# A change to a kernel

A Trainium2 kernel in raw Bass. Each change is traced through the code before it is run; then its result is given, and at the end why.

## The inputs

The reference program's inputs, by name, type and shape:

~~~text
x: float32 [12500, 128]
src: int32 [412500]
dst: int32 [412500]
edge_attr_32: float32 [412500, 32]
edge_weight: float32 [412500]
L0_gnn_w_in: float32 [128, 64]
L0_gnn_b_in: float32 [64]
L0_gnn_w_f1: float32 [32, 64]
L0_gnn_b_f1: float32 [64]
L0_gnn_w_f2: float32 [64, 64]
L0_gnn_b_f2: float32 [64]
L0_gnn_w_o1: float32 [64, 128]
L0_gnn_b_o1: float32 [128]
L0_gnn_w_o2: float32 [128, 128]
L0_gnn_b_o2: float32 [128]
L1_gnn_W: float32 [128, 128]
L1_gnn_b: float32 [128]
L1_gnn_gamma: float32 [128]
L1_gnn_beta: float32 [128]
~~~

## The kernel

This version passes the check below. Parts that the changes do not touch are left out, as marked.

~~~python
from contextlib import ExitStack
import concourse.bass as bass
from concourse import mybir
F32 = mybir.dt.float32
BF16 = mybir.dt.bfloat16
I32 = mybir.dt.int32
U32 = mybir.dt.uint32
ALU = mybir.AluOpType
ACT = mybir.ActivationFunctionType
AX = mybir.AxisListType
P = 128
N, E = 12500, 412500
D, F, R = 128, 64, 32
J = 8
GE = J * P
G = -(-E // GE)
SEEN = G * GE - E
GC = -(-G // P)
GPAD = 416
PAD_NODE = N
TRASH = N + 1
NT = 99 * P
K = 4
NP, NC = 125, 100
B = 4
NB = NC // B
BW = B * NP
LN_EPS = BN_EPS = 1e-5
ZERO_COLS = 1056
ZEROED = 48
WORK = 11808
def ready(g, depth):
    return g + 1 + depth
def free(g):
    return g + 1
def over(eng, n, body):
    with eng.Fori(0, n // 2) as i:
        body(2 * i, 0, i)
        body(2 * i + 1, 1, i)
    if n % 2:
        body(n - 1, 0, n // 2)
def pipelined(eng, n, first, step, last):
    first(0, 0, 0)
    with eng.Fori(0, n // 2) as i:
        step(2 * i, 0, i)
        step(2 * i + 1, 1, i)
    last(n - 1, 0, n // 2)
INPUTS = {"x": "x", "src": "src", "dst": "dst", "edge_attr": "edge_attr_32", "edge_weight": "edge_weight",
# ... lines 49 to 52 left out
class Memory:
    def __init__(self, nc, ctx):
        def sb(name, shape, dt=F32):
            return ctx.enter_context(nc.sbuf_tensor(name, shape, dt))
        self.h_tab = nc.dram_tensor("h_tab", [NT, F], F32)
        self.h_parts = nc.dram_tensor("h_parts", [NT, 3 * F], BF16)
        self.y_tab = nc.dram_tensor("y_tab", [NT, D], F32)
        self.agg_tab = [nc.dram_tensor(f"agg_tab{k}", [NT, F], F32) for k in range(K)]
        self.out_tab = [nc.dram_tensor(f"out_tab{k}", [NT, D], F32) for k in range(K)]
        self.src_hl = nc.dram_tensor("src_hl", [GC * P, 2, GE], BF16)
        self.dst_hl = nc.dram_tensor("dst_hl", [GC * P, 2, GE], BF16)
        self.deg_tab = nc.dram_tensor("deg_tab", [2, NT], F32)
        self.dinv_tab = nc.dram_tensor("dinv_tab", [N], F32)
# ... lines 66 to 79 left out
        self.winid = sb("winid", [P, GC * P])
        self.flag_i = sb("flag_i", [1, 1], I32)
        self.zeros = sb("zeros", [P, ZERO_COLS])
        self.w_in_s = sb("w_in_s", [D, F])
# ... lines 84 to 97 left out
        self.ps = ctx.enter_context(nc.psum_tensor("ps", [P, 8, 512], F32))
        self.xs_flat = self.xs.rearrange("p c d -> p (c d)")
        self.agg_added = [ctx.enter_context(nc.semaphore(f"agg_added{k}")) for k in range(K)]
        self.out_added = [ctx.enter_context(nc.semaphore(f"out_added{k}")) for k in range(K)]
def zero_table(eng, table, width, zeros, done):
    flat = table.rearrange("(p r) d -> p (r d)", p=P)
    per = NT * width // P // 3
    for t in range(3):
        n = per // ZERO_COLS
        eng.dma_start(flat[:, t * per:(t + 1) * per].rearrange("p (n c) -> p n c", n=n),
                      zeros[:, :].unsqueeze(1).to_broadcast([P, n, ZERO_COLS])).then_inc(done, 16)
def setup(nc, m, io):
# ... lines 110 to 127 left out
    spans = work[0:1, 5700:5700 + P]
    flag_f = work[0:1, 5900:5901]
    psT = [ps[:, 0, 0:BW], ps[:, 1, 0:BW]]
    psH = [ps[0:NP, 2, 0:B * F], ps[0:NP, 3, 0:B * F]]
# ... lines 132 to 134 left out
    with ExitStack() as ctx:
        def sem(name):
            return ctx.enter_context(nc.semaphore(name))
# ... lines 138 to 142 left out
        s_lim, s_limT, s_bc = sem("limits"), sem("limits_turned"), sem("bases_out")
        s_sp, s_fl, s_trash = sem("span_row"), sem("flag_steps"), sem("trash_set")
        s_xT, s_xTc, s_h, s_hb = sem("x_turned"), sem("xT_copied"), sem("h_made"), sem("h_biased")
        s_hst, s_hpad = [sem("h_stored0"), sem("h_stored1")], sem("h_pad_stored")
# ... lines 147 to 153 left out
        NW = 13
# ... lines 155 to 173 left out
            def store(q, s, turn):
                sp.wait_ge(s_split, 4 * q + 4)
                sp.dma_start(h_rows[:, bass.ds(q * (B * F), B * F)], hb[s]).then_inc(s_hst[s], 16)
                sp.dma_start(hp_rows[:, bass.ds(q * (B * 3 * F), B * 3 * F)],
                             hp[s].rearrange("p t n f -> p (t n f)")).then_inc(s_hst[s], 16)
            def load_x(q, s):
                sp.dma_start(xb[s], x_rows[:, bass.ds(q * (B * D), B * D)]).then_inc(s_xb[s], 16)
            def store_and_load(q, s, turn):
                store(q, s, turn)
                load_x(q + 2, s)
# ... lines 184 to 217 left out
            def copy(q, s, turn):
                act.wait_ge(s_xT, ready(q, 0))
                act.wait_ge(s_h, free(q))
                nc.scalar.copy(xT[s], psT[s]).then_inc(s_xTc, 1)
# ... lines 222 to 226 left out
        def _(pool):
# ... lines 228 to 241 left out
            for k in range(K):
                pool.wait_ge(m.agg_added[k], ZEROED)
        @block.tensor
        def _(pe):
# ... lines 246 to 272 left out
                for t in range(B):
                    tr = pe.transpose(psT[s][:, NP * t:NP * t + NP], xb[s][:, D * t:D * t + D],
                                      m.ident[0:NP, 0:NP])
                tr.then_inc(s_xT, 1)
                pe.wait_ge(s_xTc, ready(q, 2))
                pe.wait_ge(s_hb, free(q))
                for t in range(B):
                    mm = pe.matmul(psH[s][:, F * t:F * t + F], xT[s][:, NP * t:NP * t + NP], m.w_in_s[:, :],
                                   start=True, stop=True)
                mm.then_inc(s_h, 1)
            over(pe, NB, turn)
        @block.vector
        def _(dve):
            nc.vector.memset(m.w1_s[:, :, :], 0.0)
            nc.vector.memset(m.w2_s[:, :], 0.0)
            nc.vector.memset(m.zeros[:, :], 0.0).then_inc(s_const, 1)
            nc.vector.memset(ig["src"][:, (GC - 1) * GE:GC * GE], PAD_NODE).then_inc(s_pad, 1)
            nc.vector.memset(ig["dst"][:, (GC - 1) * GE:GC * GE], PAD_NODE).then_inc(s_pad, 1)
            nc.vector.memset(m.half[:, :], 0.5)
            nc.vector.memset(m.ones3[:, :], 1.0)
            nc.vector.memset(m.ones[:, :], 1.0).then_inc(s_const, 1)
            nc.vector.memset(m.split[:, :], 1.0).then_inc(s_const, 1)
            dve.wait_ge(s_const, 3)
            nc.vector.memset(m.split[0:1, :], float(P)).then_inc(s_const, 1)
            for a, name in enumerate(("src", "dst")):
                dve.wait_ge(s_idx[name], 48)
                nc.vector.tensor_copy(fg[name], ig[name]).then_inc(s_fg, 1)
            dve.wait_ge(s_fg, 2)
            v = fg["dst"].rearrange("p (c e) -> p c e", c=GC)
            nc.vector.tensor_reduce(lim[:, 0:GC], v, AX.X, ALU.min).then_inc(s_lim, 1)
            nc.vector.tensor_reduce(lim[:, GC:2 * GC], v, AX.X, ALU.max).then_inc(s_lim, 1)
            dve.wait_ge(s_lim, 2)
            nc.vector.tensor_tensor(lim[:, 2 * GC:3 * GC], lim[:, GC:2 * GC], lim[:, 0:GC],
                                    ALU.subtract).then_inc(s_lim, 1)
            dve.wait_ge(s_lim, 3)
            nc.vector.tensor_reduce(lim[:, 3 * GC:3 * GC + 1], lim[:, 2 * GC:3 * GC], AX.X, ALU.max).then_inc(s_lim, 1)
            n = 0
            for name in ("src", "dst"):
                o = cols[name].rearrange("p (g j) -> p j g", j=J)
                for c in range(GC):
                    ng = P if (c + 1) * P <= GPAD else GPAD - c * P
                    for jh in range(2):
                        dve.wait_ge(s_cols, n + 1)
                        nc.vector.tensor_copy(o[:, 4 * jh:4 * jh + 4, c * P:c * P + ng],
                                              psC[n % 2].rearrange("p (j g) -> p j g", j=4)[:, :, 0:ng]).then_inc(s_colsdone, 1)
                        n += 1
            dve.wait_ge(s_pool, 6)
            dve.wait_ge(s_colsdone, n)
            nc.vector.tensor_scalar(m.srcT[:, :], m.srcF[:, :], m.trash[:, 0:1], None, ALU.subtract).then_inc(s_srcT, 1)
            for n in range(2 * GC):
                name, c = ("src", "dst")[n // GC], n % GC
                piece = ig[name][:, c * GE:(c + 1) * GE]
                if n >= 1:
                    dve.wait_ge(s_hl, n)
                nc.vector.tensor_scalar(hi_i, piece, 7, None, ALU.logical_shift_right).then_inc(s_int, 1)
                nc.vector.tensor_scalar(lo_i, piece, P - 1, None, ALU.bitwise_and).then_inc(s_int, 1)
                dve.wait_ge(s_int, 2 * n + 2)
                if n >= 2:
                    dve.wait_ge(s_hlst[n % 2], 16 * (n // 2))
                nc.vector.tensor_copy(hl[n % 2][:, 0, :], hi_i)
                nc.vector.tensor_copy(hl[n % 2][:, 1, :], lo_i).then_inc(s_hl, 1)
            dve.wait_ge(s_limT, 2)
            nc.vector.tensor_copy(m.base_bc[:, :], psM).then_inc(s_bc, 1)
            nc.vector.tensor_copy(m.base_i[:, :], psM[0:1, :]).then_inc(s_bc, 1)
            nc.vector.tensor_scalar(work[:, 5950:5951], m.trash[:, 0:1], float(TRASH), None, ALU.subtract).then_inc(s_bc, 1)
            dve.wait_ge(s_bc, 3)
            nc.vector.tensor_scalar(m.winid[:, :], m.base_bc[:, :], work[:, 5950:5951], None, ALU.add).then_inc(s_bc, 1)
            nc.vector.tensor_reduce(flag_f, psS[0:1, 0:P], AX.X, ALU.max).then_inc(s_fl, 1)
            dve.wait_ge(s_fl, 1)
            nc.vector.tensor_scalar(m.flag_i[:, :], flag_f, float(P), None, ALU.is_lt).then_inc(s_fl, 1)
            dve.wait_ge(s_b2in, 16)
            nc.vector.tensor_copy(b2_high, b2_f).then_inc(s_b2, 1)
            dve.wait_ge(s_b2, 1)
            nc.vector.tensor_tensor(b2_rest, b2_f, b2_high, ALU.subtract).then_inc(s_b2, 1)
            nc.vector.tensor_scalar(b2_row, b2_high, m.ident[0:3, 0:1], None, ALU.mult).then_inc(s_b2, 1)
            dve.wait_ge(s_b2, 3)
            nc.vector.tensor_copy(b2_mid, b2_rest).then_inc(s_b2, 1)
            dve.wait_ge(s_b2, 4)
            nc.vector.tensor_tensor(b2_low, b2_rest, b2_mid, ALU.subtract).then_inc(s_b2, 1)
            nc.vector.scalar_tensor_tensor(b2_row, b2_mid, m.ident[0:3, 1:2], b2_row, ALU.mult, ALU.add).then_inc(s_b2, 1)
            dve.wait_ge(s_b2, 6)
            for j in range(J):
                nc.vector.scalar_tensor_tensor(m.b2_s[:, F * j:F * j + F], b2_low, m.ident[0:3, 2:3], b2_row,
                                               ALU.mult, ALU.add).then_inc(s_b2, 1)
            dve.sem_inc(s_hb, 2)
            dve.sem_inc(s_hst[0], 32)
            dve.sem_inc(s_hst[1], 32)
            dve.wait_ge(s_hl, 2 * GC)
            def bias(q, s, turn):
                dve.wait_ge(s_h, ready(q, 2))
                dve.wait_ge(s_hst[s], 32 * turn + 32)
                nc.vector.tensor_tensor(hb[s].rearrange("p (t f) -> p t f", t=B),
                                        psH[s].rearrange("p (t f) -> p t f", t=B),
                                        m.bin_s[0:NP, :].unsqueeze(1).to_broadcast([NP, B, F]), ALU.add).then_inc(s_hb, 1)
                dve.wait_ge(s_hb, ready(q, 2))
                h4, rest4 = (v.rearrange("p (t f) -> p t f", t=B) for v in (hb[s], h_rest))
                nc.vector.tensor_copy(hp[s][:, :, 0, :], h4).then_inc(s_split, 1)
                dve.wait_ge(s_split, 4 * q + 1)
                nc.vector.tensor_tensor(rest4, h4, hp[s][:, :, 0, :], ALU.subtract).then_inc(s_split, 1)
                dve.wait_ge(s_split, 4 * q + 2)
                nc.vector.tensor_copy(hp[s][:, :, 1, :], rest4).then_inc(s_split, 1)
                dve.wait_ge(s_split, 4 * q + 3)
                nc.vector.tensor_tensor(hp[s][:, :, 2, :], rest4, hp[s][:, :, 1, :], ALU.subtract).then_inc(s_split, 1)
            over(dve, NB, bias)
def filter_layer(nc, m, io):
    ps, work = m.ps, m.work
    def slots(at, width, n=2):
        return [work[:, at + width * s:at + width * s + width] for s in range(n)]
    attr = slots(0, J * R)
    weight = slots(512, J)
    srow = [v[0:2, :].bitcast(BF16) for v in slots(544, GE // 2)]
    drow = [v[0:2, :].bitcast(BF16) for v in slots(1568, GE // 2)]
    hwin = [v.bitcast(BF16) for v in slots(2640, 3 * F // 2)]
    attrT = work[:, 2832:3088]
    log1p = work[:, 3088:3600]
    relu = work[:, 3600:4112]
    hid = slots(4112, 512)
    pick = [v.bitcast(BF16) for v in slots(5136, J * P // 2)]
    same = [v.bitcast(BF16) for v in slots(7136, J * P // 2)]
    weighed = work[:, 8160:8672]
    msg = work[:, 8672:9184]
    parts = [v.bitcast(BF16) for v in slots(9184, 3 * J * F // 2)]
    summed = slots(10720, J * F)
    sidx = [v.bitcast(U32) for v in slots(11744, J)]
    earlier = slots(11760, J)
    first = work[:, 11776:11776 + J]
    count = slots(11784, 2)
    gidx = [v.bitcast(U32) for v in slots(11788, J)]
    grow = slots(5136, J * F)
    one_lo = work[:, 6160:6672].bitcast(BF16)
    one_hi = work[:, 6672:6672 + 396].bitcast(BF16)
    dst_i = work[:, 2592:2592 + J].bitcast(I32)
    lo_i = work[:, 2600:2600 + J].bitcast(I32)
    hi_i = work[:, 2608:2608 + J].bitcast(I32)
    lo_f = work[:, 2616:2616 + J]
    hi_f = work[:, 2624:2624 + J]
    NHI = NT // P
    deg_hl = work[0:NHI, 8160:8160 + P]
    degrow = m.arena[0:2, :]
# ... lines 412 to 419 left out
    with ExitStack() as ctx:
        def sem(name):
            return ctx.enter_context(nc.semaphore(name))
# ... lines 423 to 440 left out
        def load(sp, g, s, turn, windows, last=False):
            at = E - GE if last else g * GE
            sp.dma_start(attr[s], io["edge_attr"][bass.ds(at, GE), :].rearrange("(p j) r -> p (j r)", p=P)).then_inc(loaded[s], 16)
            sp.dma_start(weight[s], io["edge_weight"][bass.ds(at, GE)].rearrange("(p j) -> p j", p=P)).then_inc(loaded[s], 16)
            sp.dma_start(srow[s], m.src_hl[bass.ds(g, 1), :, :].rearrange("o t e -> (o t) e")).then_inc(loaded[s], 16)
            if windows:
                sp.dma_start(drow[s], m.dst_hl[bass.ds(g, 1), :, :].rearrange("o t e -> (o t) e")).then_inc(loaded[s], 16)
                base = sp.value_load(m.base_i[0:1, bass.ds(g, 1)], min_val=0, max_val=N)
                sp.dma_start(hwin[s], m.h_parts[bass.ds(base, P), :]).then_inc(loaded[s], 16)
        def loads(windows):
            return 16 * (5 if windows else 3)
        def sync_way(sp, windows):
            load(sp, 0, 0, 0, windows)
            load(sp, 1, 1, 0, windows)
            with sp.Fori(0, (G - 3) // 2) as i:
                for s in range(2):
                    sp.wait_ge(msg_done, 2 * i + s + 2)
                    load(sp, 2 * i + s + 2, s, i + 1, windows)
            sp.wait_ge(msg_done, G - 3 + 2)
            load(sp, G - 1, 0, 0, windows, last=True)
        @block.sync
        def _(sp):
            flag = sp.value_load(m.flag_i[0:1, 0:1], min_val=0, max_val=1)
            with sp.If(flag == 1):
                sync_way(sp, True)
# ... lines 466 to 487 left out
        def pick_half(pe, g, s, q):
            pe.wait_ge(pick_done, 2 * g + q + 1)
            pe.matmul(ps_dst, m.split[:, :], drow[s][:, 512 * q:512 * q + 512], start=True, stop=True).then_inc(dst_out, 1)
        def pe_front_b(pe, g, s, turn, windows):
            pe.wait_ge(attr_copied, ready(g, 1))
            for q in range(4):
                mm = pe.matmul(ps_hid[:, P * q:P * q + P], m.w1_s[:, q % 2, :], attrT[:, P * (q // 2):P * (q // 2) + P],
                               start=True, stop=True)
            mm.then_inc(hid_made, 1)
# ... lines 497 to 520 left out
        def pe_back_b(pe, g, s, turn, windows):
            pe.wait_ge(same_done, ready(g, 1))
            pe.wait_ge(low_done, ready(g, 1))
            pe.wait_ge(sum_copied, free(g))
            for j in range(J):
                for n in range(3):
                    at = J * F * n + F * j
                    mm = pe.matmul(ps_sum[:, F * j:F * j + F], same[s][:, P * j:P * j + P], parts[s][:, at:at + F],
                                   start=(n == 0), stop=(n == 2))
            mm.then_inc(sum_made, 1)
        def tensor_way(pe, windows):
            def first_(g, s, turn):
                pe_front_a(pe, g, s, turn, windows)
                pe_front_b(pe, g, s, turn, windows)
                if windows:
                    pick_half(pe, g, s, 1)
            def step(g, s, turn):
                n, ns, nturn = g + 1, 1 - s, turn + s
                pe_front_a(pe, n, ns, nturn, windows)
                pe_front_b(pe, n, ns, nturn, windows)
                pe_back_a(pe, g, s, turn, windows)
                if windows:
                    pick_half(pe, n, ns, 1)
                pe_back_b(pe, g, s, turn, windows)
            def last(g, s, turn):
                pe_back_a(pe, g, s, turn, windows)
                pe_back_b(pe, g, s, turn, windows)
            pipelined(pe, G, first_, step, last)
        @block.tensor
        def _(pe):
# ... lines 551 to 554 left out
            pe.sem_inc(deg_counted, 1)
            flag = pe.value_load(m.flag_i[0:1, 0:1], min_val=0, max_val=1)
            with pe.If(flag == 1):
                tensor_way(pe, True)
# ... lines 559 to 563 left out
        def act_front(act, g, s, turn):
            act.wait_ge(attr_turned, ready(g, 0))
            act.wait_ge(hid_made, free(g))
            nc.scalar.copy(attrT, ps_attr).then_inc(attr_copied, 1)
            act.wait_ge(hid_made, ready(g, 1))
            act.wait_ge(hid_done, free(g))
            nc.scalar.activation(log1p, ps_hid, ACT.Abs, bias=m.b1_s[:, 0:1]).then_inc(act_steps, 1)
            nc.scalar.activation(relu, ps_hid, ACT.Relu, bias=m.b1_s[:, 0:1])
            act.wait_ge(act_steps, 2 * g + 1)
            nc.scalar.activation(log1p, log1p, ACT.Exp, scale=-1.0).then_inc(act_steps, 1)
            act.wait_ge(act_steps, 2 * g + 2)
            nc.scalar.activation(log1p, log1p, ACT.Ln, scale=0.5, bias=m.half[:, 0:1]).then_inc(ln_made, 1)
        def act_back(act, g, s, turn):
            act.wait_ge(msg_done, ready(g, 1))
            act.wait_ge(sum_made, free(g))
            nc.scalar.copy(parts[s][:, 0:J * F], msg).then_inc(high_done, 1)
            act.wait_ge(rest_done, ready(g, 0))
            nc.scalar.copy(parts[s][:, J * F:2 * J * F], msg).then_inc(mid_done, 1)
            act.wait_ge(sum_made, ready(g, 2))
            for k in range(K):
                act.wait_ge(m.agg_added[k], 32 * g + ZEROED - 32)
            nc.scalar.copy(summed[s], ps_sum).then_inc(sum_copied, 1)
        @block.scalar
        def _(act):
            act.preload_act_table_set("natural_log_exp_and_others")
            act.sem_inc(attr_copied, 1)
            act.sem_inc(ln_made, 1)
            act.sem_inc(sum_copied, 1)
            def step(g, s, turn):
                act_front(act, g + 1, 1 - s, turn + s)
                act_back(act, g, s, turn)
            pipelined(act, G, lambda g, s, t: act_front(act, g, s, t), step, lambda g, s, t: act_back(act, g, s, t))
        def dve_pick(dve, g, s, q):
            if q == 0:
                dve.wait_ge(row_picked, free(g))
            dve.wait_ge(dst_out, 2 * g + q + 1)
            half = P // 2
            nc.vector.tensor_scalar(pick[s].rearrange("w (j e) -> w e j", j=J)[:, half * q:half * q + half, :],
                                    ps_dst.rearrange("w (e j) -> w e j", j=J), m.winid[:, bass.ds(g, 1)], 0.0,
                                    ALU.is_equal, ALU.add, accum_out=count[s][:, q:q + 1]).then_inc(pick_done, 1)
        def dve_onehots(dve, g, s):
            nc.vector.tensor_copy(dst_i, m.dstF[:, bass.ds(g * J, J)]).then_inc(digits, 1)
            dve.wait_ge(digits, 5 * g + 1)
            nc.vector.tensor_scalar(hi_i, dst_i, 7, None, ALU.logical_shift_right).then_inc(digits, 1)
            nc.vector.tensor_scalar(lo_i, dst_i, P - 1, None, ALU.bitwise_and).then_inc(digits, 1)
            dve.wait_ge(digits, 5 * g + 3)
            nc.vector.tensor_copy(hi_f, hi_i).then_inc(digits, 1)
# ... lines 611 to 618 left out
        def dve_front_a(dve, g, s, turn, windows):
            if windows:
                dve_pick(dve, g, s, 0)
            else:
                if not isinstance(g, int):
                    dve.wait_ge(msg_done, g)
                nc.vector.tensor_copy(gidx[s], m.dstF[:, bass.ds(g * J, J)]).then_inc(gidx_done, 1)
        def dve_same(dve, g, s, tiles):
            if 0 in tiles:
                dve.wait_ge(src_out, ready(g, 0))
                dve.wait_ge(sum_made, free(g))
            for j in tiles:
                mm = nc.vector.scalar_tensor_tensor(same[s][:, P * j:P * j + P], ps_src.rearrange("p (e j) -> p j e", j=J)[:, j, :],
                                                    m.srcF[:, bass.ds(g * J + j, 1)], m.below[:, :], ALU.is_equal, ALU.mult,
                                                    accum_out=earlier[s][:, j:j + 1])
            if J - 1 in tiles:
                mm.then_inc(same_done, 1)
        def dve_front_b(dve, g, s, turn, windows):
# ... lines 637 to 644 left out
            for k in range(K):
                dve.wait_ge(m.agg_added[k], 32 * g + ZEROED - 32)
            nc.vector.tensor_scalar(sidx[s], first, m.trash[:, 0:1], None, ALU.add).then_inc(idx_done, 1)
            dve.wait_ge(ln_made, ready(g, 1))
            dve.wait_ge(filt_made, free(g))
# ... lines 650 to 663 left out
        def dve_rest(dve, g, s):
            dve.wait_ge(high_done, ready(g, 0))
            nc.vector.tensor_tensor(msg, msg, parts[s][:, 0:J * F], ALU.subtract).then_inc(rest_done, 1)
        def dve_low(dve, g, s):
            dve.wait_ge(mid_done, ready(g, 0))
            nc.vector.tensor_tensor(parts[s][:, 2 * J * F:], msg, parts[s][:, J * F:2 * J * F], ALU.subtract).then_inc(low_done, 1)
        def dve_degrees(dve, g, windows):
            if windows:
                base = dve.value_load(m.base_i[0:1, bass.ds(g, 1)], min_val=0, max_val=N)
                dve.wait_ge(deg_turned, ready(g, 0))
                here = degrow[:, bass.ds(base, P)]
                nc.vector.tensor_tensor(here, here, ps_deg, ALU.add).then_inc(deg_added, 1)
                dve.wait_ge(deg_added, ready(g, 1))
        def vector_way(dve, windows):
            def first_(g, s, turn):
                dve_front_a(dve, g, s, turn, windows)
                dve_same(dve, g, s, range(J))
                dve_front_b(dve, g, s, turn, windows)
            def step(g, s, turn):
                n, ns, nturn = g + 1, 1 - s, turn + s
                dve_front_a(dve, n, ns, nturn, windows)
                dve_back(dve, g, s, turn, windows)
                dve_same(dve, n, ns, range(0, J // 2))
                dve_rest(dve, g, s)
                dve_same(dve, n, ns, range(J // 2, J))
                dve_degrees(dve, g, windows)
                dve_low(dve, g, s)
                dve_front_b(dve, n, ns, nturn, windows)
            def last(g, s, turn):
                dve_back(dve, g, s, turn, windows)
                dve_rest(dve, g, s)
                dve_degrees(dve, g, windows)
                dve_low(dve, g, s)
            pipelined(dve, G, first_, step, last)
        @block.vector
        def _(dve):
# ... lines 700 to 706 left out
            dve.wait_ge(deg_added, 1)
            flag = dve.value_load(m.flag_i[0:1, 0:1], min_val=0, max_val=1)
            with dve.If(flag == 1):
                vector_way(dve, True)
# ... lines 711 to 717 left out
        def gather(pool, g, s, turn):
            pool.wait_ge(gidx_done, ready(g, 0))
            if not isinstance(g, int):
                pool.wait_ge(msg_done, g)
            pool.sem_inc(pool_turn, 1)
            for j in range(J):
                nc.gpsimd.indirect_dma_start(
                    out=grow[s][:, F * j:F * j + F], out_offset=None, in_=m.h_tab[:, :],
                    in_offset=bass.IndirectOffsetOnAxis(ap=gidx[s][:, j:j + 1], axis=0)).then_inc(gathered[s], 16)
        def scatter(pool, g, s, turn):
            pool.wait_ge(idx_done, ready(g, 0))
            pool.wait_ge(sum_copied, ready(g, 1))
            for j in range(J):
                k = j % K
                pool.wait_ge(m.agg_added[k], 32 * g + 16 * (j // K) + ZEROED)
                pool.sem_inc(pool_turn, 1)
                nc.gpsimd.indirect_dma_start(
                    out=m.agg_tab[k][:, :], out_offset=bass.IndirectOffsetOnAxis(ap=sidx[s][:, j:j + 1], axis=0),
                    in_=summed[s][:, F * j:F * j + F], in_offset=None,
                    compute_op=ALU.add).then_inc(m.agg_added[k], 16)
        @block.gpsimd
        def _(pool):
            flag = pool.value_load(m.flag_i[0:1, 0:1], min_val=0, max_val=1)
            with pool.If(flag == 1):
                over(pool, G, lambda g, s, turn: scatter(pool, g, s, turn))
            with pool.Else():
                def step(g, s, turn):
                    gather(pool, g + 1, 1 - s, turn + s)
                    scatter(pool, g, s, turn)
                pipelined(pool, G, lambda g, s, t: gather(pool, g, s, t), step, lambda g, s, t: scatter(pool, g, s, t))
            for k in range(K):
                pool.wait_ge(m.agg_added[k], 32 * G + ZEROED)
def layer_norm_stats(nc, dve, m, work_at, steps, waited, base, q, s, mv):
    dve.sem_inc(waited, 1)
# ... lines 752 to 763 left out
def node_update(nc, m, io):
# ... lines 765 to 771 left out
    LN_AT = 5632
# ... lines 773 to 786 left out
    with ExitStack() as ctx:
        def sem(name):
            return ctx.enter_context(nc.semaphore(name))
# ... lines 790 to 805 left out
            def load(q, s, turn):
                sp.wait_ge(agg_sum, free(q))
                for k in range(K):
                    sp.dma_start(tabs[s][:, B * F * k:B * F * k + B * F],
                                 m.agg_tab[k][0:N, :].rearrange("(p c) d -> p (c d)", p=NP)[:, bass.ds(q * (B * F), B * F)]
                                 ).then_inc(tabs_in[s], 16)
# ... lines 812 to 814 left out
            def store(q, s, turn):
                sp.wait_ge(y_scaled, ready(q, 1))
                sp.dma_start(m.y_tab[0:N, :].rearrange("(p c) d -> p (c d)", p=NP)[:, bass.ds(q * (B * D), B * D)],
                             yb[s]).then_inc(y_stored[s], 16)
# ... lines 819 to 827 left out
            def turn_agg(q, s):
                pe.wait_ge(agg_sum, ready(q, 2))
                pe.wait_ge(agg_copied, free(q))
                for t in range(B):
                    tr = pe.matmul(ps_a[s][:, NP * t:NP * t + NP], agg[s][:, F * t:F * t + F], m.ident[0:NP, 0:NP],
                                   start=True, stop=True)
                tr.then_inc(agg_turned, 1)
            def hidden(q, s):
                pe.wait_ge(agg_copied, ready(q, 2))
                pe.wait_ge(ln_made, free(q))
                pe.matmul(ps_h[s], m.wo1_s[:, :], aggT[s], start=True, stop=True).then_inc(hid_made, 1)
            def output(q, s):
                pe.wait_ge(hid_done, ready(q, 1))
                pe.wait_ge(res_done, free(q))
                pe.matmul(ps_o[s], m.ones[:, 0:NP], m.bo2_s[:, :], start=True, stop=False, skip_group_check=True)
                for t in range(B):
                    mm = pe.matmul(ps_o[s][:, D * t:D * t + D], hid[s][:, NP * t:NP * t + NP], m.wo2_s[:, :],
                                   start=False, stop=(t == B - 1), skip_group_check=True)
                mm.then_inc(out_made, 1)
            def first(q, s, turn):
                turn_agg(q, s)
                hidden(q, s)
            def step(q, s, turn):
                turn_agg(q + 1, 1 - s)
                hidden(q + 1, 1 - s)
                output(q, s)
# ... lines 854 to 857 left out
            def turn_x(q, s):
                pe.wait_ge(x_done, ready(q, 0))
                pe.wait_ge(xT_copied, free(q))
                for t in range(B):
                    tr = pe.transpose(ps_xT[s][:, NP * t:NP * t + NP], xn[s][:, D * t:D * t + D],
                                      m.ident[0:NP, 0:NP])
                tr.then_inc(x_turned, 1)
            def times_w(q, s):
                pe.wait_ge(xT_copied, ready(q, 2))
                if not isinstance(q, int):
                    pe.wait_ge(y_scaled, q)
                for t in range(B):
                    mm = pe.matmul(ps_y[s][:, D * t:D * t + D], xT[s][:, NP * t:NP * t + NP], m.W_s[:, :],
                                   start=True, stop=True)
                mm.then_inc(y_made, 1)
            def turn_y(q, s):
                pe.wait_ge(y_scaled, ready(q, 1))
                pe.wait_ge(yT_copied, free(q))
                for t in range(B):
                    tr = pe.transpose(ps_yT[s][:, NP * t:NP * t + NP], yb[s][:, D * t:D * t + D], m.ident[0:NP, 0:NP])
                tr.then_inc(y_turned, 1)
            def first_y(q, s, turn):
                turn_x(q, s)
                times_w(q, s)
            def step_y(q, s, turn):
                turn_x(q + 1, 1 - s)
                times_w(q + 1, 1 - s)
                turn_y(q, s)
            pipelined(pe, NB, first_y, step_y, lambda q, s, turn: turn_y(q, s))
        @block.gpsimd
        def _(pool):
            pool.sem_inc(x_kept, 2)
            def keep(q, s, turn):
                pool.wait_ge(x_done, ready(q, 0))
                pool.sem_inc(x_seen, 1)
                nc.gpsimd.tensor_copy(m.xs_flat[:, bass.ds(q * (B * D), B * D)], xn[s]).then_inc(x_kept, 1)
            over(pool, NB, keep)
# ... lines 895 to 901 left out
            def step(q, s, turn):
                act.wait_ge(agg_turned, ready(q, 2))
                act.wait_ge(hid_made, free(q))
                nc.scalar.copy(aggT[s], ps_a[s]).then_inc(agg_copied, 1)
                act.wait_ge(hid_made, ready(q, 2))
                act.wait_ge(hid_done, free(q))
                nc.scalar.activation(log1p, ps_h[s], ACT.Abs, bias=m.bo1_s[:, 0:1]).then_inc(act_steps, 1)
                nc.scalar.activation(relu, ps_h[s], ACT.Relu, bias=m.bo1_s[:, 0:1])
                act.wait_ge(act_steps, 2 * q + 1)
                nc.scalar.activation(log1p, log1p, ACT.Exp, scale=-1.0).then_inc(act_steps, 1)
                act.wait_ge(act_steps, 2 * q + 2)
                nc.scalar.activation(log1p, log1p, ACT.Ln, scale=0.5, bias=m.half[:, 0:1]).then_inc(ln_made, 1)
# ... lines 914 to 921 left out
            def step_y(q, s, turn):
                act.wait_ge(x_turned, ready(q, 2))
                act.wait_ge(y_made, free(q))
                nc.scalar.copy(xT[s], ps_xT[s]).then_inc(xT_copied, 1)
                act.wait_ge(y_made, ready(q, 2))
                act.wait_ge(y_stored[s], 16 * turn + 16)
                act.wait_ge(y_turned, free(q))
                for t in range(B):
                    last = nc.scalar.activation(yb[s][:, D * t:D * t + D], ps_y[s][:, D * t:D * t + D], ACT.Copy,
                                                scale=m.dinv[:, bass.ds(q * B + t, 1)])
                last.then_inc(y_scaled, 1)
            over(act, NB, step_y)
        @block.vector
        def _(dve):
# ... lines 936 to 943 left out
            def sum_tables(q, s, turn):
                dve.wait_ge(tabs_in[s], 16 * K * (turn + 1))
                dve.wait_ge(agg_turned, free(q))
                nc.vector.tensor_reduce(agg[s], tabs[s].rearrange("p (k n) -> p n k", k=K), AX.X,
                                        ALU.add).then_inc(agg_sum, 1)
            def add_hidden(q, s, turn):
                dve.wait_ge(ln_made, ready(q, 2))
                dve.wait_ge(out_made, free(q))
                nc.vector.tensor_tensor(hid[s], relu, log1p, ALU.add).then_inc(hid_done, 1)
            def residual(q, s, turn):
                dve.wait_ge(out_made, ready(q, 2))
                here = m.xs_flat[:, bass.ds(q * (B * D), B * D)]
                nc.vector.tensor_tensor(here, here, ps_o[s], ALU.add).then_inc(res_done, 1)
                dve.wait_ge(res_done, ready(q, 2))
                layer_norm_stats(nc, dve, m, LN_AT, steps, waited, 3 * q, q, s, mv)
            def first(q, s, turn):
                sum_tables(q, s, turn)
                add_hidden(q, s, turn)
            def step(q, s, turn):
                sum_tables(q + 1, 1 - s, turn + s)
                add_hidden(q + 1, 1 - s, turn + s)
                residual(q, s, turn)
            pipelined(dve, NB, first, step, residual)
            dve.wait_ge(steps, 3 * NB)
            mvv = mv.rearrange("p (c s) -> p c s", s=2)
            nc.vector.tensor_scalar(var, mvv[:, :, 1], LN_EPS, None, ALU.add).then_inc(var_done, 1)
            dve.wait_ge(std_done, 1)
            nc.vector.reciprocal(rstd, rstd).then_inc(rstd_done, 1)
            dve.wait_ge(rstd_done, 1)
            dve.sem_inc(yT_copied, 2)
            def norm(q, s, turn):
                dve.wait_ge(x_kept, free(q))
                dve.wait_ge(x_turned, free(q))
                for t in range(B):
                    here = m.xs_flat[:, bass.ds(q * (B * D) + t * D, D)]
                    last = nc.vector.tensor_scalar(xn[s][:, D * t:D * t + D], here, mv[:, bass.ds(q * (2 * B) + 2 * t, 1)],
                                                   rstd[:, bass.ds(q * B + t, 1)], ALU.subtract, ALU.mult)
                last.then_inc(x_done, 1)
            def keep_yT(q, s, turn):
                dve.wait_ge(y_turned, ready(q, 2))
                nc.vector.tensor_copy(rows[:, bass.ds(q * B, B), :], ps_yT[s].rearrange("f (t p) -> f t p", t=B)).then_inc(yT_copied, 1)
            def step_y(q, s, turn):
                norm(q + 1, 1 - s, turn)
                keep_yT(q, s, turn)
            pipelined(dve, NB, norm, step_y, keep_yT)
def graph_layer(nc, m, io):
    ps, work = m.ps, m.work
    def slots(at, width):
        return [work[:, at + width * s:at + width * s + width] for s in range(2)]
# ... lines 993 to 1010 left out
    with ExitStack() as ctx:
        def sem(name):
            return ctx.enter_context(nc.semaphore(name))
# ... lines 1014 to 1022 left out
        def gather(pool, g, s, turn, used):
            pool.wait_ge(gidx_done, ready(g, 0))
            pool.wait_ge(used, free(g))
            pool.sem_inc(pool_turn, 1)
            for j in range(J):
                nc.gpsimd.indirect_dma_start(
                    out=grow[s][:, D * j:D * j + D], out_offset=None, in_=m.y_tab[:, :],
                    in_offset=bass.IndirectOffsetOnAxis(ap=gidx[s][:, j:j + 1], axis=0)).then_inc(gathered[s], 16)
        def scatter(pool, g, s, turn):
            pool.wait_ge(idx_done, ready(g, 0))
            pool.wait_ge(sum_copied, ready(g, 1))
            for j in range(J):
                k = j % K
                pool.wait_ge(m.out_added[k], 32 * g + 16 * (j // K) + ZEROED)
                pool.sem_inc(pool_turn, 1)
                nc.gpsimd.indirect_dma_start(
                    out=m.out_tab[k][:, :], out_offset=bass.IndirectOffsetOnAxis(ap=sidx[s][:, j:j + 1], axis=0),
                    in_=summed[s][:, D * j:D * j + D], in_offset=None,
                    compute_op=ALU.add).then_inc(m.out_added[k], 16)
        @block.gpsimd
        def _(pool):
            flag = pool.value_load(m.flag_i[0:1, 0:1], min_val=0, max_val=1)
            with pool.If(flag == 1):
                over(pool, G, lambda g, s, turn: gather(pool, g, s, turn, win_made))
            with pool.Else():
                for k in range(K):
                    zero_table(pool, m.out_tab[k], D, m.zeros, m.out_added[k])
                def step(g, s, turn):
                    gather(pool, g + 1, 1 - s, turn + s, sum_made)
                    scatter(pool, g, s, turn)
                pipelined(pool, G, lambda g, s, turn: gather(pool, g, s, turn, sum_made), step,
                          lambda g, s, turn: scatter(pool, g, s, turn))
                for k in range(K):
                    pool.wait_ge(m.out_added[k], 32 * G + ZEROED)
                pool.sem_inc(all_added, 1)
            pool.wait_ge(pool_turn, G)
        @block.tensor
        def _(pe):
            pe.sem_inc(win_made, 2)
            pe.sem_inc(sum_made, 2)
            flag = pe.value_load(m.flag_i[0:1, 0:1], min_val=0, max_val=1)
            with pe.If(flag == 1):
                def window(g, s, turn):
                    pe.wait_ge(gathered[s], 128 * turn + 128)
                    pe.wait_ge(pick_done, ready(g, 0))
                    pe.wait_ge(win_added, free(g))
                    for j in range(J):
                        mm = pe.matmul(ps_win[s], grow[s][:, D * j:D * j + D], pick[s][:, P * j:P * j + P],
                                       start=(j == 0), stop=(j == J - 1))
                    mm.then_inc(win_made, 1)
                over(pe, G, window)
            with pe.Else():
                def spread(g, s, turn):
                    pe.wait_ge(loaded[s], 16 * turn + 16)
                    pe.wait_ge(same_done, free(g))
                    for q in range(2):
                        mm = pe.matmul(ps_dst[:, 512 * q:512 * q + 512], m.split[:, :], drow[s][:, 512 * q:512 * q + 512],
                                       start=True, stop=True)
                    mm.then_inc(dst_out, 1)
                def sums(g, s, turn):
                    pe.wait_ge(same_done, ready(g, 1))
                    pe.wait_ge(gathered[s], 128 * turn + 128)
                    pe.wait_ge(sum_copied, free(g))
                    for j in range(J):
                        mm = pe.matmul(ps_sum[:, D * j:D * j + D], same[s][:, P * j:P * j + P], grow[s][:, D * j:D * j + D],
                                       start=True, stop=True)
                    mm.then_inc(sum_made, 1)
                def step(g, s, turn):
                    spread(g + 1, 1 - s, turn + s)
                    sums(g, s, turn)
                pipelined(pe, G, spread, step, sums)
                with pe.Fori(0, NB) as q:
                    pe.wait_ge(tot_done, q + 1)
                    for t in range(B):
                        tr = pe.transpose(ps_tot[:, NP * t:NP * t + NP], total[:, D * t:D * t + D], m.ident[0:NP, 0:NP])
                    tr.then_inc(tot_turned, 1)
            pe.wait_ge(gathered[0], 128)
        @block.sync
        def _(sp):
            flag = sp.value_load(m.flag_i[0:1, 0:1], min_val=0, max_val=1)
            with sp.If(flag == 0):
                def load(g, s, turn):
                    sp.wait_ge(same_done, g)
                    sp.dma_start(drow[s], m.dst_hl[bass.ds(g, 1), :, :].rearrange("o t e -> (o t) e")).then_inc(loaded[s], 16)
                sp.dma_start(drow[0], m.dst_hl[0, :, :]).then_inc(loaded[0], 16)
                sp.dma_start(drow[1], m.dst_hl[1, :, :]).then_inc(loaded[1], 16)
                with sp.Fori(0, (G - 3) // 2) as i:
                    load(2 * i + 2, 0, None)
                    load(2 * i + 3, 1, None)
                load(G - 1, 0, None)
                sp.wait_ge(all_added, 1)
                with sp.Fori(0, NB) as q:
                    sp.wait_ge(tot_added, q + 1)
                    for k in range(K):
                        sp.dma_start(tabs[:, B * D * k:B * D * k + B * D],
                                     m.out_tab[k][0:N, :].rearrange("(p c) d -> p (c d)", p=NP)[:, bass.ds(q * (B * D), B * D)]
                                     ).then_inc(tabs_in, 16)
            with sp.Else():
                sp.sem_inc(all_added, 1)
            sp.wait_ge(all_added, 1)
        @block.scalar
        def _(act):
            flag = act.value_load(m.flag_i[0:1, 0:1], min_val=0, max_val=1)
            with act.If(flag == 0):
                act.sem_inc(sum_copied, 1)
                def copy(g, s, turn):
                    act.wait_ge(sum_made, ready(g, 2))
                    for k in range(K):
                        act.wait_ge(m.out_added[k], 32 * g + ZEROED - 32)
                    nc.scalar.copy(summed[s], ps_sum).then_inc(sum_copied, 1)
                over(act, G, copy)
            with act.Else():
                act.sem_inc(all_added, 1)
            act.wait_ge(all_added, 1)
        def same_rows(dve, g, s):
            dve.wait_ge(dst_out, ready(g, 0))
            dve.wait_ge(sum_made, free(g))
            for j in range(J):
                mm = nc.vector.scalar_tensor_tensor(same[s][:, P * j:P * j + P], ps_dst.rearrange("p (e j) -> p j e", j=J)[:, j, :],
                                                    m.dstF[:, bass.ds(g * J + j, 1)], m.below[:, :], ALU.is_equal, ALU.mult,
                                                    accum_out=earlier[s][:, j:j + 1])
            mm.then_inc(same_done, 1)
            nc.vector.tensor_scalar(dstT, m.dstF[:, bass.ds(g * J, J)], m.trash[:, 0:1], None, ALU.subtract).then_inc(dstT_done, 1)
            dve.wait_ge(same_done, ready(g, 1))
            dve.wait_ge(dstT_done, ready(g, 0))
            nc.vector.scalar_tensor_tensor(first, earlier[s], 1.0, dstT, ALU.is_equal, ALU.mult).then_inc(first_done, 1)
            dve.wait_ge(first_done, ready(g, 0))
            for k in range(K):
                dve.wait_ge(m.out_added[k], 32 * g + ZEROED - 32)
            nc.vector.tensor_scalar(sidx[s], first, m.trash[:, 0:1], None, ALU.add).then_inc(idx_done, 1)
        def indices(dve, g, s, turn, used):
            dve.wait_ge(used, free(g))
            nc.vector.tensor_copy(gidx[s], m.srcF[:, bass.ds(g * J, J)]).then_inc(gidx_done, 1)
        @block.vector
        def _(dve):
            dve.sem_inc(win_added, 2)
            dve.sem_inc(same_done, 1)
            flag = dve.value_load(m.flag_i[0:1, 0:1], min_val=0, max_val=1)
            with dve.If(flag == 1):
                def front(g, s, turn):
                    indices(dve, g, s, turn, win_made)
                    nc.vector.tensor_scalar(place[s], m.dstF[:, bass.ds(g * J, J)], m.base_bc[:, bass.ds(g, 1)], None,
                                            ALU.subtract).then_inc(place_done, 1)
                    dve.wait_ge(place_done, ready(g, 0))
                    dve.wait_ge(win_made, free(g))
                    nc.vector.tensor_tensor(pick[s].rearrange("p (j w) -> p j w", j=J),
                                            m.iota_w[:, :].unsqueeze(1).to_broadcast([P, J, P]),
                                            place[s].unsqueeze(2).to_broadcast([P, J, P]), ALU.is_equal).then_inc(pick_done, 1)
                def back(g, s, turn):
                    base = dve.value_load(m.base_i[0:1, bass.ds(g, 1)], min_val=0, max_val=N)
                    dve.wait_ge(win_made, ready(g, 2))
                    here = m.arena[:, bass.ds(base, P)]
                    nc.vector.tensor_tensor(here, here, ps_win[s], ALU.add).then_inc(win_added, 1)
                    dve.wait_ge(win_added, ready(g, 2))
                def step(g, s, turn):
                    front(g + 1, 1 - s, turn + s)
                    back(g, s, turn)
                pipelined(dve, G, front, step, back)
            with dve.Else():
                def gfront(g, s, turn):
                    indices(dve, g, s, turn, sum_made)
                    same_rows(dve, g, s)
                over(dve, G, gfront)
                dve.sem_inc(tot_added, 1)
                with dve.Fori(0, NB) as q:
                    dve.wait_ge(tabs_in, q * (16 * K) + 16 * K)
                    nc.vector.tensor_reduce(total, tabs.rearrange("p (k n) -> p n k", k=K), AX.X, ALU.add).then_inc(tot_done, 1)
                    dve.wait_ge(tot_turned, q + 1)
                    here = rows[:, bass.ds(q * B, B), :]
                    nc.vector.tensor_tensor(here, here, ps_tot.rearrange("f (t p) -> f t p", t=B), ALU.add).then_inc(tot_added, 1)
            dve.wait_ge(gidx_done, G)
def norm_and_store(nc, m, io):
    ps, work = m.ps, m.work
    drow = [work[0:1, 512 * s:512 * s + BW] for s in range(2)]
    stats = work[:, 1024:1024 + 6 * NB]
    mean_var = work[:, 1200:1202]
    std, scale, shift = work[:, 1202:1203], work[:, 1203:1204], work[:, 1204:1205]
    var_eps, mean_scale = work[:, 1205:1206], work[:, 1206:1207]
    turned = [work[:, 1536 + 512 * s:1536 + 512 * s + BW] for s in range(2)]
    LN_AT = 2600
    mv = work[0:NP, 2700:2700 + 2 * NC]
    rstd = work[0:NP, 2900:2900 + NC]
    var = work[0:NP, 3000:3000 + NC]
    ps_d = [ps[:, s, 0:BW] for s in range(2)]
    ps_r = [ps[0:NP, 2 + s, :] for s in range(2)]
    rows = m.arena[:, 0:N].rearrange("f (p c) -> f c p", c=NC)
    with ExitStack() as ctx:
        def sem(name):
            return ctx.enter_context(nc.semaphore(name))
        row_in = [sem("dinv_row0"), sem("dinv_row1")]
        spread, scaled, bn_steps, bn_agg = sem("dinv_spread"), sem("sums_scaled"), sem("bn_steps"), sem("bn_aggregated")
        bn_std, bn_ready = sem("bn_std"), sem("bn_ready")
        relu_done, turned_back, res_done, steps = sem("relu_done"), sem("turned_back"), sem("residual2"), sem("ln2_steps")
        waited = sem("ln2_waited")
        var_done, std_done, rstd_done, x_done, stored = (
            sem("var2_done"), sem("std2_done"), sem("rstd2_done"), sem("x2_done"), sem("out_stored"))
        block = ctx.enter_context(nc.Block())
        @block.sync
        def _(sp):
            def load(q, s, turn):
                sp.wait_ge(spread, free(q))
                sp.dma_start(drow[s], m.dinv_tab[bass.ds(q * BW, BW)].rearrange("(o n) -> o n", o=1)).then_inc(row_in[s], 16)
            over(sp, NB, load)
            flat = io["out"].rearrange("(p c) d -> p (c d)", p=NP)
            with sp.Fori(0, NB) as q:
                sp.wait_ge(x_done, q + 1)
                sp.dma_start(flat[:, bass.ds(q * (B * D), B * D)], m.xs_flat[:, bass.ds(q * (B * D), B * D)]).then_inc(stored, 16)
            sp.wait_ge(stored, 16 * NB)
        @block.tensor
        def _(pe):
            pe.sem_inc(spread, 2)
            def row(q, s, turn):
                pe.wait_ge(row_in[s], 16 * turn + 16)
                pe.wait_ge(scaled, free(q))
                pe.matmul(ps_d[s], m.ones[:, :], drow[s], start=True, stop=True).then_inc(spread, 1)
            over(pe, NB, row)
            pe.sem_inc(turned_back, 2)
            def back(q, s, turn):
                pe.wait_ge(relu_done, ready(q, 0))
                pe.wait_ge(res_done, free(q))
                for t in range(B):
                    tr = pe.transpose(ps_r[s][:, D * t:D * t + D], turned[s][:, NP * t:NP * t + NP], m.ident[:, :])
                tr.then_inc(turned_back, 1)
            over(pe, NB, back)
        @block.scalar
        def _(act):
            act.wait_ge(bn_agg, 2)
            nc.scalar.activation(std, var_eps, ACT.Sqrt).then_inc(bn_std, 1)
            act.wait_ge(bn_ready, 4)
            def normed(q, s, turn):
                act.wait_ge(turned_back, free(q))
                nc.scalar.activation(turned[s].rearrange("f (t p) -> f t p", t=B), rows[:, bass.ds(q * B, B), :], ACT.Relu,
                                     bias=shift, scale=scale).then_inc(relu_done, 1)
            over(act, NB, normed)
            act.wait_ge(var_done, 1)
            nc.scalar.activation(rstd, var, ACT.Sqrt).then_inc(std_done, 1)
        @block.vector
        def _(dve):
            dve.sem_inc(scaled, 2)
            def scale_sums(q, s, turn):
                here = m.arena[:, bass.ds(q * BW, BW)]
                dve.wait_ge(spread, ready(q, 2))
                nc.vector.tensor_tensor(here, here, ps_d[s], ALU.mult).then_inc(scaled, 1)
                dve.wait_ge(scaled, ready(q, 2))
                nc.vector.tensor_scalar(here, here, m.gbb[:, 0:1], None, ALU.add).then_inc(bn_steps, 1)
                dve.wait_ge(bn_steps, 2 * q + 1)
                dve.sem_inc(waited, 1)
                nc.vector.bn_stats(stats[:, bass.ds(q * 6, 6)], here).then_inc(bn_steps, 1)
# ... lines 1271 to 1273 left out
            dve.wait_ge(bn_agg, 1)
            nc.vector.tensor_scalar(var_eps, mean_var[:, 1:2], BN_EPS, None, ALU.add).then_inc(bn_agg, 1)
            dve.wait_ge(bn_std, 1)
            nc.vector.reciprocal(std, std).then_inc(bn_ready, 1)
# ... lines 1278 to 1284 left out
            def residual(q, s, turn):
                dve.wait_ge(turned_back, ready(q, 2))
                here = m.xs_flat[:, bass.ds(q * (B * D), B * D)]
                nc.vector.tensor_tensor(here, here, ps_r[s], ALU.add).then_inc(res_done, 1)
                dve.wait_ge(res_done, ready(q, 2))
                layer_norm_stats(nc, dve, m, LN_AT, steps, waited, 3 * q, q, s, mv)
            over(dve, NB, residual)
            dve.wait_ge(steps, 3 * NB)
            nc.vector.tensor_scalar(var, mv.rearrange("p (c s) -> p c s", s=2)[:, :, 1], LN_EPS, None, ALU.add).then_inc(var_done, 1)
            dve.wait_ge(std_done, 1)
            nc.vector.reciprocal(rstd, rstd).then_inc(rstd_done, 1)
# ... lines 1296 to 1302 left out
def program(nc, io):
    with ExitStack() as ctx:
        m = Memory(nc, ctx)
        setup(nc, m, io)
        filter_layer(nc, m, io)
        node_update(nc, m, io)
        graph_layer(nc, m, io)
        norm_and_store(nc, m, io)
def kernel(**inputs):
# ... lines 1312 to 1316 left out
    for name, given in INPUTS.items():
        a = np.ascontiguousarray(inputs[given])
        arrays[f"in_{name}"] = a
        io[name] = nc.dram_tensor(f"in_{name}", a.shape, mybir.dt.from_np(a.dtype), kind="ExternalInput").ap()
    io["out"] = nc.dram_tensor("out", (N, D), F32, kind="ExternalOutput").ap()
# ... lines 1322 to 1325 left out
~~~

## The check

Each version is built for the chip and then run in the instruction-level simulator with its race detector on. The run must end, and the outputs must be finite and agree with the reference within bounds. A version can fail by a data race, a semaphore race, a deadlock, NaN or inf, wrong values, a read of memory that it has not written, or a refusal by the build. The simulator fills memory that was never written with NaN and refuses most reads of bytes that still belong to an earlier tile.

## Change 1, to the kernel above

~~~diff
--- before.py
+++ after.py
@@ -339,7 +339,7 @@
             nc.vector.tensor_scalar(m.winid[:, :], m.base_bc[:, :], work[:, 5950:5951], None, ALU.add).then_inc(s_bc, 1)
             nc.vector.tensor_reduce(flag_f, psS[0:1, 0:P], AX.X, ALU.max).then_inc(s_fl, 1)
             dve.wait_ge(s_fl, 1)
-            nc.vector.tensor_scalar(m.flag_i[:, :], flag_f, float(P), None, ALU.is_lt).then_inc(s_fl, 1)
+            nc.vector.tensor_scalar(m.flag_i[:, :], flag_f, 0.0, None, ALU.is_lt).then_inc(s_fl, 1)
             dve.wait_ge(s_b2in, 16)
             nc.vector.tensor_copy(b2_high, b2_f).then_inc(s_b2, 1)
             dve.wait_ge(s_b2, 1)
~~~

### Trace

1. One hunk, in `setup`'s vector block. The second operand of the compare that writes `m.flag_i[:, :]` goes from `float(P)` (128.0) to `0.0`. Buffers `flag_f` and `flag_i`, the operation `is_lt`, and the increment of `s_fl` are unchanged. No shape, bank, slot or semaphore count moves.

2. What value results? `lim[:, GC:2*GC]` holds the maxima, `lim[:, 0:GC]` the minima, and `ALU.subtract` takes maximum minus minimum of one piece, so every span is at least 0. `flag_f` is the maximum of the row `psS[0:1, 0:P]`, produced by left-out tensor lines. With non-negative spans, `flag_f < 0.0` is 0. The value stays inside `min_val=0, max_val=1`, and an fp32 immediate is what the Trainium skill gives for a scalar operand of the Vector engine.

3. Consequence: each engine that branches reads the same `flag_i`, so all of these take the flag==0 side in `filter_layer` and `graph_layer`. The engines cannot disagree on the branch. Both sides were already built, so no new instruction faces the builder. The question becomes whether the general side is correct.

4. Counts: GE = 1024, G = ceil(412500/1024) = 403, odd. `pipelined` runs steps 0..401 and `last` 402; `over` runs 0..401 and 402. Loads in `graph_layer` are 0, 1, then 2..401 through 200 trips, then 402 in slot 0. All groups are covered.

5. Filter side without windows. `gather` fetches 8 columns from `h_tab` by `gidx[s]`. Could `gidx[s]` or `grow[s]` be overwritten early? Both rewrites sit behind `msg_done, g`; `ready(g, 1)` shows a starting credit of one, so a count of g means group g-2 is done. For g = 2 that is group 0, for g = 402 group 400. `grow` takes 5136..6160, `one_lo` 6160..6672, `one_hi` up to 7068, `same` starts at 7136: disjoint. `dve_back`, `pe_front_a`, `dve_onehots` and the Else bodies here are left out in part; nothing is assumed against them.

6. Graph side, slots. `load` for g waits `same_done, g`; with one credit this means group g-2 was compared, so `drow[s]` has been read. `spread(g+1)` waits `same_done` g+2, group g compared, before rewriting `ps_dst`. `indices` waits `sum_made` g+1 with two credits: group g-2 summed, hence gathered. `sums` waits `sum_copied` g+1: group g-1 copied. For g = 0 each wait is met by credits; for g = 402 the wants are 402, 403, 403, reached by earlier groups. No cycle appears.

7. Scatter duplicates. The Trainium skill says an accumulate-add index repeated in one DMA loses additions. `first` is `(earlier == 1) * (dst - trash)`, and `sidx` adds `trash` back, so repeated rows go to the partition's trash row. `winid` subtracts TRASH from the same column to form a window offset, consistent with TRASH + p, up to 12628 < NT = 12672. Between DMAs, `out_added[k]` at 32g + 16(j//K) + 48 orders every addition to table k, including after the zeroing.

8. Is `out_added[k]` at `32 * g + ZEROED - 32` unsafe for g = 0? The value is 16 while three zeroing DMAs, 48 in total, may be in flight, so this wait alone proves none finished. Nothing depends on it at g = 0: `summed[0]` and `sidx[0]` have no earlier scatter. From g = 1 on, the want is 48 or more, and for g = 2 it is 80, meaning scatter 0 finished. Scatter itself waits the full 48. Whether the detector objects to the partial count at g = 0 is a remaining risk; it guards no bytes.

9. Final fold. Pool waits 32·403 + 48 on each table, then increments `all_added`; sync loads only after it. `tabs_in` wants 64q + 64 for four DMAs. The next load waits `tot_added` q+1 with one credit, so `tabs` was reduced and `ps_tot` read. PE's next transpose waits `tot_done`. For q = 0, 12 and 24 the wants are 64, 832 and 1600, matching what is issued. The flag==1 side's increments of `all_added` are not executed, and none is missing: pool supplies the one needed.

10. Result agreement: the general side computes the same sums from `h_tab` and `y_tab` without assuming windows, then adds into `rows` as the window side does into `arena`.

11. Weighing: the change selects the general path always, a path that needs no span condition. The riskiest new access is the accumulate scatter into `out_tab`, closed by `pool.wait_ge(m.out_added[k], 32 * g + 16 * (j // K) + ZEROED)`. Residual risk is the partial wait of step 8 and unseen Else lines. The forecast is that it passes.

Verdict before the run: it passes the check (chance of passing: 77 in 100).

### Result

The version failed with a semaphore race.

~~~text
SemaphoreRace: DVE (I-4148) waits for semaphore $104 out_added0 >= 16, which can be met by Pool (I-3402) (incremented it to 16) and also by Pool (I-3404) (incremented it to 48): on hardware the wait may pass after either.
~~~

## Trying a fix

Step 8 found this partial count: in `same_rows`, DVE (I-4148) at g = 0 wants 16 on out_added0, while Pool's I-3402 (to 16) and I-3404 (to 48) are unordered zeroing. Both `ZEROED - 32` waits, DVE's and the scalar `copy`'s, get a first want of 48, still affine.

~~~diff
--- before.py
+++ after.py
@@ -1129,5 +1129,5 @@
                     act.wait_ge(sum_made, ready(g, 2))
                     for k in range(K):
-                        act.wait_ge(m.out_added[k], 32 * g + ZEROED - 32)
+                        act.wait_ge(m.out_added[k], 32 * g + ZEROED)
                     nc.scalar.copy(summed[s], ps_sum).then_inc(sum_copied, 1)
                 over(act, G, copy)
@@ -1149,5 +1149,5 @@
             dve.wait_ge(first_done, ready(g, 0))
             for k in range(K):
-                dve.wait_ge(m.out_added[k], 32 * g + ZEROED - 32)
+                dve.wait_ge(m.out_added[k], 32 * g + ZEROED)
             nc.vector.tensor_scalar(sidx[s], first, m.trash[:, 0:1], None, ALU.add).then_inc(idx_done, 1)
         def indices(dve, g, s, turn, used):
~~~

At g = 0 both waits count all 48. Later they count scatters up to g - 1, and scatter g follows them through `idx_done` and `sum_copied`, so no uncounted increment races. The stronger want risks a deadlock, but scatter g - 1 needs from group g only `gidx_done` and a loaded `drow`, both available before the wait. A second fault in the newly run branch, partly in left-out lines, is the main risk; passing is likelier. Chance of passing: 77 in 100.

The patched version passed the check.

The run confirms that wanting 48 at g = 0 removes the race and that the general branch passes the check; it was not run on a chip. The scalar hunk was not run alone. The patch adds more order than needed: from g = 1, DVE and Act wait for scatter g - 1 instead of g - 2 (at g = 1, instead of the zeroing alone), giving up that overlap of the two slots. That I-3402 and I-3404 are zeroing follows from the printed counts: `zero_table` takes the semaphore to 48 in three steps of 16, and `scatter` adds nothing before 48.

## Why change 1 failed

The deciding rule is the message's: a wait that different unordered increments can meet is a semaphore race. Here the increment to 48 is ordered neither after the wait for 16 nor after the increment that this wait counts, since nothing waits between the three DMAs. The Trainium skill agrees that an intermediate value does not tell which bytes of concurrent DMAs have landed. In the passing kernel flag==1 skips these lines of `graph_layer`. By the code only the checker objects to the first trip, since `scatter` waits for the full total before adding.

The trace in hindsight. Step 8 left the detector's objection as a remaining risk with the words "it guards no bytes". That answers whether data is harmed. The check fails a semaphore race on its own terms and needs no endangered byte. Step 11 left it as residual risk although the wait is certain to be reached on this branch.

A comparison would have shown the gap. In `filter_layer` the same expression on `agg_added` is safe at g = 0 because Pool's part of `setup` ends with `pool.wait_ge(m.agg_added[k], ZEROED)`, so the total is reached before that block. In `graph_layer` of the failing version the zeroing and the waits share one block, with no such wait on DVE or Act.

Step 10's agreement of values was asserted rather than traced. The patched version passed, so the values on the general branch agree within the check's bounds.

To carry over. When a change sends execution down a branch that did not run before, evaluate each semaphore wait at each trip, the first included: a wait that different unordered increments can meet is a semaphore race for this checker when an increment beyond its threshold is ordered neither after it nor after the increments that it counts, even when the wait protects no data.
